# A change to a kernel

A Trainium2 kernel in Tile for eight cores. Each change is traced through the code before it is run; then its result is given, and at the end why.

## The inputs

From the reference program:

~~~python
kernel_name = 'mk_prb_d2_jaxref_r4_18b752'
~~~

The reference program's inputs, by name, type and shape, before any split over the cores:

~~~text
L0_attn_x: bfloat16 [8, 512, 256]
L0_attn_W_DKV: bfloat16 [256, 64]
L0_attn_W_UK: bfloat16 [64, 256]
L0_attn_W_UV: bfloat16 [64, 256]
L0_attn_W_UQ: bfloat16 [256, 256]
L0_attn_W_O: bfloat16 [256, 256]
L0_ffn_w1_w: bfloat16 [1024, 256]
L0_ffn_w1_s: bfloat16 [1024]
L0_ffn_w2_w: bfloat16 [1024, 256]
L0_ffn_w2_s: bfloat16 [1024]
L0_ffn_h1_w: bfloat16 [1024, 1024]
L0_ffn_h1_s: bfloat16 [1024]
L0_ffn_h2_w: bfloat16 [1024, 1024]
L0_ffn_h2_s: bfloat16 [1024]
L0_ffn_w3_w: bfloat16 [256, 1024]
L0_ffn_w3_s: bfloat16 [256]
L1_attn_Wqkv: bfloat16 [768, 256]
L1_attn_Wout: bfloat16 [256, 256]
L1_attn_Wpos: bfloat16 [16, 4]
L1_attn_coeffs: bfloat16 [4, 101]
L1_ffn_controller: bfloat16 [256, 16, 4]
L1_ffn_f1: bfloat16 [256, 16, 4, 64]
L1_ffn_f2: bfloat16 [16, 4, 64, 256]
L1_ffn_bias: bfloat16 [16, 4, 64]
~~~

## The kernel

This version passes the check below.

~~~python
import numpy as np
import ml_dtypes
import concourse.bass as bass
import concourse.tile as tile
from concourse import mybir
from concourse.replica_groups import get_cc_xor_peer_info
BF = mybir.dt.bfloat16
F32 = mybir.dt.float32
I32 = mybir.dt.int32
A = mybir.ActivationFunctionType
OP = mybir.AluOpType
AX = mybir.AxisListType
_SHIFT = 20.0
_SUM_MIN = 1e-25
_SUM_MAX = 1e30
_BIAS_MAX = 4.0
_BATCH = ("core_a", "core_b", "hbm")
def input_shard_spec():
    return {"L0_attn_x": (_BATCH, None, None)}
def _const_bf16():
    c = np.zeros((128, 128 + 128 + 1024 + 32), np.float32)
    p = np.arange(128)
    c[:, 0:128] = np.eye(128)
    c[:, 128:256] = (np.arange(128)[None, :] >= p[:, None])
    u = np.abs(np.arange(1024) - 511).astype(np.float32)
    idx = np.round((u / np.float32(511)) * np.float32(127))
    idx = np.clip(idx, 0, 127)
    c[:, 256:288] = (p[:, None] // 16 == np.arange(32)[None, :])
    c[:, 288:1312] = np.maximum(idx[None, :] - p[:, None], 0) * (p[:, None] < 101)
    return c.astype(ml_dtypes.bfloat16)
def _const_f32():
    p = np.arange(128)
    c = np.zeros((128, 20), np.float32)
    c[:, 0] = (p // 16) % 2 == 0
    c[:, 1] = (p // 16) % 2 == 1
    c[:, 2:18] = np.linspace(0.0, 1e-6, 16, dtype=np.float32)[None, :]
    c[:, 18] = p % 4 != 3
    c[:, 19] = 4.0 * (p % 4 == 3)
    return c
def kernel(tc: tile.TileContext, ins: dict, outs: list) -> None:
    nc = tc.nc
    out = outs[0]
    cb_d = nc.inline_tensor(_const_bf16(), name="cb_const")
    cf_d = nc.inline_tensor(_const_f32(), name="cf_const")
    b_scr = nc.dram_tensor("b_scr", [16, 1024], F32)
    e_scr = nc.dram_tensor("e_scr", [16, 1024], BF)
    i_scr = nc.dram_tensor("i_scr", [32, 64, 256], BF)
    with (
        tc.sbuf_pool(name="wts", bufs=1) as wp,
        tc.sbuf_pool(name="act", bufs=1) as ap,
        tc.sbuf_pool(name="rot", bufs=4) as rp,
        tc.psum_pool(name="psc", bufs=2) as psc,
        tc.psum_pool(name="pctx", bufs=1) as pctx,
        tc.psum_pool(name="pmm", bufs=3) as pmm,
    ):
        with tc.block(schedule_with_timeline_sim=True):
            def load2(name, d, cols, eng=nc.sync):
                t = wp.tile([128, 2, cols], BF, name=name)
                eng.dma_start(t[:], d.rearrange("(a p) c -> p a c", p=128))
                return t
            def loadT(name, d, rows_, cols):
                t = wp.tile([128, cols // 128, rows_], BF, name=name)
                nc.sync.dma_start_transpose(t[:], d)
                return t
            warm = rp.tile([128, 512], BF, name="warm", tag="P", bufs=6)
            nc.vector.memset(warm[:], 0.0)
            wps = pmm.tile([128, 512], F32, name="mm", tag="mm")
            for _ in range(19):
                nc.tensor.matmul(wps[:], warm[:, 0:128], warm[:], start=True, stop=True)
            x_sb = ap.tile([128, 4, 256], BF, name="x_sb")
            nc.sync.dma_start(x_sb[:], ins["L0_attn_x"][:, :, :].rearrange("o (t p) d -> p (o t) d", p=128))
            ca = wp.tile([128, 288], BF, name="ca")
            nc.scalar.dma_start(ca[:], cb_d[:, 0:288])
            ident, causal, blk = ca[:, 0:128], ca[:, 128:256], ca[:, 256:288]
            cf = wp.tile([128, 20], F32, name="cf")
            nc.scalar.dma_start(cf[:], cf_d[:, :])
            maskE, maskO = cf[:, 0:1], cf[:, 1:2]
            wdkv = load2("wdkv", ins["L0_attn_W_DKV"][:, :], 64, nc.scalar)
            wuq = load2("wuq", ins["L0_attn_W_UQ"][:, :], 256, nc.scalar)
            wuk = wp.tile([64, 256], BF, name="wuk")
            nc.scalar.dma_start(wuk[:], ins["L0_attn_W_UK"][:, :])
            wuv = wp.tile([64, 256], BF, name="wuv")
            nc.scalar.dma_start(wuv[:], ins["L0_attn_W_UV"][:, :])
            w1T = loadT("w1T", ins["L0_ffn_w1_w"][:, :], 1024, 256)
            w2T = loadT("w2T", ins["L0_ffn_w2_w"][:, :], 1024, 256)
            rows = wp.tile([64, 128], BF, name="rows")
            for i, k in enumerate(("L0_ffn_w1_s", "L0_ffn_w2_s", "L0_ffn_h1_s", "L0_ffn_h2_s")):
                nc.gpsimd.dma_start(rows[8 * i : 8 * i + 8, :], ins[k][:].rearrange("(m p) -> m p", p=128))
            nc.gpsimd.dma_start(
                rows[32:64, :], ins["L1_ffn_bias"][:, :, :].rearrange("e s f -> (e s f)").rearrange("(m p) -> m p", p=128)
            )
            coef = wp.tile([4, 101], BF, name="coef")
            nc.gpsimd.dma_start(coef[:], ins["L1_attn_coeffs"][:, :])
            wposT = wp.tile([4, 16], BF, name="wposT")
            nc.gpsimd.dma_start(wposT[:], ins["L1_attn_Wpos"][:, :].rearrange("h f -> f h"), allow_slow_non_contiguous=True)
            w3s = wp.tile([128, 256], BF, name="w3s")
            nc.gpsimd.dma_start(w3s[:], ins["L0_ffn_w3_s"][:].partition_broadcast(128))
            h1T = loadT("h1T", ins["L0_ffn_h1_w"][:, :], 1024, 1024)
            cm = wp.tile([128, 1024], BF, name="cm")
            nc.sync.dma_start(cm[:], cb_d[:, 288:1312])
            h2T = loadT("h2T", ins["L0_ffn_h2_w"][:, :], 1024, 1024)
            w3T = loadT("w3T", ins["L0_ffn_w3_w"][:, :], 256, 1024)
            wo = load2("wo", ins["L0_attn_W_O"][:, :], 256)
            wqkvT = loadT("wqkvT", ins["L1_attn_Wqkv"][:, :], 768, 256)
            woutT = loadT("woutT", ins["L1_attn_Wout"][:, :], 256, 256)
            ctrl = load2("ctrl", ins["L1_ffn_controller"][:, :, :].rearrange("d e s -> d (e s)"), 64)
            def mmt(shape, dt=F32):
                return pmm.tile(shape, dt, name="mm", tag="mm")
            nh = ap.tile([128, 4], F32, name="nh")
            nc.gpsimd.memset(nh[:], -0.5)
            def transpose4(src, dst, flipped=None):
                for c in range(2):
                    ps = mmt([128, 512], BF)
                    for t in range(4):
                        nc.tensor.transpose(ps[:, 128 * t : 128 * t + 128], src[:, t, 128 * c : 128 * c + 128], ident)
                    nc.vector.tensor_copy(dst[:, c, :], ps[:])
                    if flipped is not None:
                        nc.vector.tensor_copy(
                            flipped[:, c, :].rearrange("p (t k) -> p t k", t=4),
                            ps[:].rearrange("p (t k) -> p t k", t=4)[:, :, ::-1],
                        )
            rec = ap.tile([128, 128], F32, name="rec")
            cnt = ap.tile([128, 2], BF, name="cnt")
            def count_safe(layer):
                r = rec[:, 64 * layer : 64 * layer + 64]
                ok = rp.tile([128, 64], F32, name="ok", tag="ok", bufs=2)
                nc.vector.tensor_scalar(ok[:], r, 1.0 / _SUM_MAX, None, OP.is_ge)
                nc.vector.scalar_tensor_tensor(
                    ok[:], r, 1.0 / _SUM_MIN, ok[:], OP.is_le, OP.mult, accum_out=cnt[:, layer : layer + 1]
                )
            def unsafe_flag():
                ps = mmt([1, 1])
                nc.tensor.matmul(ps[:], cnt[:, 0:1], ones[:], start=True, stop=False)
                nc.tensor.matmul(ps[:], b_ok[:], ones[0:16, :], start=False, stop=False)
                nc.tensor.matmul(ps[:], cnt[:, 1:2], ones[:], start=False, stop=True)
                flag = ap.tile([1, 1], I32, name="flag")
                nc.vector.tensor_scalar(flag[:], ps[:], 2 * 8192 + 16 - 0.5, None, OP.is_lt)
                return flag
            def safe_attention(qT, keys, v_sb, ctx, causal_layer):
                band = wp.tile([128, 896], F32, name="band", tag="w1T")
                if causal_layer:
                    nc.gpsimd.memset(band[:, 0:384], 0.0)
                    nc.gpsimd.memset(band[:, 384:896], -1e30)
                    nc.vector.tensor_tensor(band[:, 384:512], causal, ident, OP.subtract)
                    nc.vector.tensor_scalar(band[:, 384:512], band[:, 384:512], -1e30, None, OP.mult)
                with tc.For_i(0, 4, 1) as qt:
                    qx = rp.tile([128, 2, 128], BF, name="qx", tag="t2", bufs=2)
                    nc.vector.tensor_copy(qx[:], qT[:, :, bass.ds(qt * 128, 128)])
                    for h in range(16):
                        c = h // 8
                        rows_, kx = keys(h)
                        if not causal_layer:
                            band = wp.tile([128, 896], F32, name="band", tag="w1T")
                            nc.sync.dma_start(band[:], bass.AP(b_scr, 1024 * h, [[1, 128], [1, 896]]))
                        sps = psc.tile([128, 2, 512], F32, name="sps", tag="sps")
                        nc.tensor.matmul(sps[:, 0, :], qx[rows_, c, :], kx, start=True, stop=True)
                        lgt = rp.tile([128, 512], F32, name="lgt", tag="th", bufs=2)
                        if causal_layer:
                            nc.vector.scalar_tensor_tensor(
                                lgt[:], sps[:, 0, :], 0.25, band[:, bass.ds(384 - qt * 128, 512)], OP.mult, OP.add
                            )
                        else:
                            for kt in range(4):
                                k_ = slice(128 * kt, 128 * kt + 128)
                                nc.vector.scalar_tensor_tensor(
                                    lgt[:, k_], sps[:, 0, k_], 0.25, band[:, bass.ds(384 - 128 * kt + qt * 128, 128)], OP.mult, OP.add
                                )
                        st = rp.tile([128, 4], F32, name="sst", tag="sst")
                        nc.vector.tensor_reduce(st[:, 0:1], lgt[:], AX.X, OP.max)
                        nc.vector.tensor_scalar(st[:, 1:2], st[:, 0:1], -1.0, None, OP.mult)
                        P = rp.tile([128, 512], BF, name="P", tag="P", bufs=6)
                        nc.scalar.activation(P[:], lgt[:], A.Exp, bias=st[:, 1:2], accum_out=st[:, 2:3])
                        nc.vector.reciprocal(st[:, 3:4], st[:, 2:3])
                        tps = mmt([128, 512], BF)
                        for kt in range(4):
                            nc.tensor.transpose(tps[:, 128 * kt : 128 * kt + 128], P[:, 128 * kt : 128 * kt + 128], ident)
                        PT = rp.tile([128, 512], BF, name="PT", tag="P", bufs=6)
                        nc.vector.tensor_copy(PT[:], tps[:])
                        ops = mmt([128, 16])
                        for kt in range(4):
                            nc.tensor.matmul(
                                ops[:], PT[:, 128 * kt : 128 * kt + 128], v_sb[:, kt, h, 0:16], start=kt == 0, stop=kt == 3
                            )
                        nc.vector.tensor_scalar(
                            ctx[:, bass.ds(qt, 1), 16 * h : 16 * h + 16].rearrange("p a d -> p (a d)"), ops[:], st[:, 3:4], None, OP.mult
                        )
            eps = wp.tile([128, 1], F32, name="eps")
            nc.gpsimd.memset(eps[:], 1e-5)
            shift = wp.tile([128, 1], F32, name="shift")
            nc.gpsimd.memset(shift[:], -_SHIFT)
            ones = wp.tile([128, 1], BF, name="ones")
            nc.gpsimd.memset(ones[:], 1.0)
            blkf = ap.tile([128, 8], F32, name="blkf")
            nc.vector.tensor_copy(blkf[:], blk[:, 0:8])
            sc = wp.tile([128, 64], F32, name="sc")
            ps = mmt([128, 64], BF)
            nc.tensor.transpose(ps[:], rows[:], ident[0:64, 0:64])
            nc.vector.tensor_copy(sc[:], ps[:])
            w1h = wp.tile([128, 8], F32, name="w1h")
            nc.vector.tensor_scalar(w1h[:], sc[:, 0:8], 0.5, None, OP.mult)
            s12 = wp.tile([128, 8], F32, name="s12")
            nc.vector.tensor_tensor(s12[:], w1h[:], sc[:, 8:16], OP.mult)
            h1s, h2s, ebias = sc[:, 16:24], sc[:, 24:32], sc[:, 32:64]
            xn0 = ap.tile([128, 4, 256], BF, name="xn0")
            xn0T = ap.tile([128, 2, 512], BF, name="xn0T")
            st0 = ap.tile([128, 4, 6], F32, name="st0")
            mv0 = ap.tile([128, 4, 2], F32, name="mv0")
            rs0 = ap.tile([128, 4], F32, name="rs0")
            for i in range(2):
                for t in (2 * i, 2 * i + 1):
                    nc.vector.bn_stats(st0[:, t, :], x_sb[:, t, :])
                    nc.vector.bn_aggr(mv0[:, t, :], st0[:, t, :])
                pair = rs0[:, 2 * i : 2 * i + 2]
                nc.scalar.activation(pair, mv0[:, 2 * i : 2 * i + 2, 1], A.Sqrt, bias=eps[:])
                nc.vector.reciprocal(pair, pair)
                for t, eng in ((2 * i, nc.vector), (2 * i + 1, nc.gpsimd)):
                    eng.tensor_scalar(xn0[:, t, :], x_sb[:, t, :], mv0[:, t, 0:1], rs0[:, t : t + 1], OP.subtract, OP.mult)
                tp = mmt([128, 2, 256], BF)
                for c in range(2):
                    for t in range(2):
                        nc.tensor.transpose(tp[:, c, 128 * t : 128 * t + 128], xn0[:, 2 * i + t, 128 * c : 128 * c + 128], ident)
                cp = nc.scalar.copy if i else nc.vector.tensor_copy
                cp(xn0T[:, :, 256 * i : 256 * i + 256], tp[:])
            qT = ap.tile([128, 2, 512], BF, name="qT", bufs=2)
            kE = ap.tile([128, 2, 512], BF, name="kE")
            kO = ap.tile([128, 2, 512], BF, name="kO")
            v_sb = ap.tile([128, 4, 16, 17], BF, name="v_sb", bufs=2)
            nc.gpsimd.memset(v_sb[:, :, :, 16:17], 1.0)
            ckvT = ap.tile([64, 512], BF, name="ckvT")
            ps = mmt([64, 512])
            for a in range(2):
                nc.tensor.matmul(ps[:], wdkv[:, a, :], xn0T[:, a, :], start=a == 0, stop=a == 1)
            nc.vector.tensor_copy(ckvT[:], ps[:])
            def qk0(c):
                ps = mmt([128, 512])
                for a in range(2):
                    nc.tensor.matmul(ps[:], wuq[:, a, 128 * c : 128 * c + 128], xn0T[:, a, :], start=a == 0, stop=a == 1)
                nc.scalar.copy(qT[:, c, :], ps[:])
                ps = mmt([128, 512])
                nc.tensor.matmul(ps[:], wuk[:, 128 * c : 128 * c + 128], ckvT[:], start=True, stop=True)
                nc.scalar.activation(kE[:, c, :], ps[:], A.Copy, scale=maskE)
                nc.vector.tensor_scalar(kO[:, c, :], ps[:], maskO, None, OP.mult)
            qk0(0)
            for t in range(2):
                ps = mmt([128, 2, 256])
                for i in range(2):
                    tt = 2 * t + i
                    nc.tensor.matmul(ps[:, i, :], ckvT[:, 128 * tt : 128 * tt + 128], wuv[:], start=True, stop=True)
                nc.vector.tensor_copy(v_sb[:, 2 * t : 2 * t + 2, :, 0:16], ps[:].rearrange("p t (h d) -> p t h d", h=16))
            ctx = ap.tile([128, 4, 256], BF, name="ctx", bufs=2)
            def score(dst, qT, kx, rows_, c, kt, q0, W):
                nc.tensor.matmul(
                    dst, kx[rows_, c, 128 * kt : 128 * kt + 128], qT[rows_, c, q0 : q0 + W], start=True, stop=True
                )
            def keys0(h):
                r = 32 * (h % 8 // 2)
                return slice(r, r + 32), (kO if h % 2 else kE)[r : r + 32, h // 8, :]
            def pv(cps, P, v_sb, kt, q0, heads, g, qts, first, last):
                for n, i in enumerate(heads):
                    for qt in qts:
                        nc.tensor.matmul(
                            cps[:, qt, i, :],
                            P(n)[:, 128 * qt - q0 : 128 * qt - q0 + 128],
                            v_sb[:, kt, 4 * g + i, :],
                            start=first and n == 0 and qt == qts[0],
                            stop=last and n == len(heads) - 1 and qt == qts[-1],
                            skip_group_check=True,
                        )
            def scores4(qT, kE, kO, g, kt, q0, W):
                sps = psc.tile([128, 2, 2, 256], F32, name="sps", tag="sps")
                for par, kx in enumerate((kE, kO)):
                    for j in range(2):
                        r = 64 * (g % 2) + 32 * j
                        score(sps[:, j, par, 0:W], qT, kx, slice(r, r + 32), g // 2, kt, q0, W)
                P = rp.tile([128, 2, 2, 256], BF, name="P", tag="P", bufs=6)
                e = nc.scalar.activation(P[:, :, :, 0:W], sps[:, :, :, 0:W], A.Exp, bias=shift[:], scale=0.25)
                return P, e
            def scores2(qT, kx, g, kt, q0, W):
                sps = psc.tile([128, 2, 512], F32, name="sps", tag="sps")
                for j in range(2):
                    r = 64 * (g % 2) + 32 * j
                    score(sps[:, j, 0:W], qT, kx, slice(r, r + 32), g // 2, kt, q0, W)
                P = rp.tile([128, 2, 512], BF, name="P", tag="P", bufs=6)
                e = nc.scalar.activation(P[:, :, 0:W], sps[:, :, 0:W], A.Exp, bias=shift[:], scale=0.25)
                return P, e
            def behind(ins, other):
                tc.add_manual_dep(
                    ins.ins,
                    other.ins.name,
                    mybir.DependencyInfo(mybir.DependencyClass.NoSync, mybir.DependencyReason.DATA),
                    reason="order on the engine",
                )
            def finish_group(cps, g, rec, ctx):
                rg = rec[:, 16 * g : 16 * g + 16].rearrange("p (t r) -> p t r", t=4)
                nc.vector.reciprocal(rg, cps[:, :, :, 16])
                nc.vector.tensor_tensor(
                    ctx[:, :, 64 * g : 64 * g + 64].rearrange("p t (r d) -> p t r d", r=4),
                    cps[:, :, :, 0:16],
                    rg.unsqueeze(3).to_broadcast([128, 4, 4, 16]),
                    OP.mult,
                )
            state = {}
            def l0_front(g, kt):
                W = 512 - 128 * kt
                q0 = 128 * kt
                out_ = []
                if W <= 256:
                    P, e = scores4(qT, kE, kO, g, kt, q0, W)
                    diag = P[:, :, :, 0:128].rearrange("p j k q -> p (j k) q")
                    nc.vector.tensor_tensor(diag, diag, causal.unsqueeze(1).to_broadcast([128, 4, 128]), OP.mult)
                    out_.append((lambda n: P[:, n // 2, n % 2, :], range(4)))
                else:
                    for par, kx in enumerate((kE, kO)):
                        P, e = scores2(qT, kx, g, kt, q0, W)
                        diag = P[:, :, 0:128]
                        nc.vector.tensor_tensor(diag, diag, causal.unsqueeze(1).to_broadcast([128, 2, 128]), OP.mult)
                        out_.append((lambda n, P=P: P[:, n, :], (par, 2 + par)))
                state["exp"] = e
                return out_
            def l0_back(g, kt, parts):
                if kt == 0:
                    state["cps"] = pctx.tile([128, 4, 4, 17], F32, name="cps", tag="cps")
                for n, (P, heads) in enumerate(parts):
                    pv(state["cps"], P, v_sb, kt, 128 * kt, heads, g, range(kt, 4), kt == 0 and n == 0, kt == 3)
                if kt == 3:
                    finish_group(state["cps"], g, rec[:, 0:64], ctx)
            hT = ap.tile([128, 8, 512], BF, name="hT")
            u1 = ap.tile([128, 8, 512], BF, name="u1")
            g1 = u1
            g2 = ap.tile([128, 8, 512], BF, name="g2", tag="hT")
            def ffn_in(m):
                if m % 2:
                    pair = psc.tile([128, 2, 512], F32, name="sps", tag="sps")
                    pa, pb = pair[:, 0, :], pair[:, 1, :]
                else:
                    pa, pb = mmt([128, 512])[:], mmt([128, 512])[:]
                for w, p_ in ((w1T, pa), (w2T, pb)):
                    for a in range(2):
                        nc.tensor.matmul(p_, w[:, a, 128 * m : 128 * m + 128], xn0T[:, a, :], start=a == 0, stop=a == 1)
                th = rp.tile([128, 512], F32, name="th", tag="th", bufs=2)
                nc.scalar.activation(th[:], pa, A.Tanh, scale=w1h[:, m : m + 1])
                t2 = rp.tile([128, 512], F32, name="t2", tag="t2", bufs=2)
                nc.vector.scalar_tensor_tensor(t2[:], th[:], 1.0, pa, OP.add, OP.mult)
                nc.vector.scalar_tensor_tensor(hT[:, m, :], pb, s12[:, m : m + 1], t2[:], OP.mult, OP.mult)
            def ffn_h1(m):
                ps = mmt([128, 512])
                for a in range(8):
                    nc.tensor.matmul(ps[:], h1T[:, a, 128 * m : 128 * m + 128], hT[:, a, :], start=a == 0, stop=a == 7)
                nc.vector.tensor_scalar(u1[:, m, :], ps[:], h1s[:, m : m + 1], None, OP.mult)
            b_ok = wp.tile([16, 1], BF, name="b_ok")
            E = wp.tile([128, 16, 896], BF, name="E")
            At = wp.tile([101, 16], BF, name="At")
            e_sb = ap.tile([16, 1024], BF, name="e_sb", tag="xn1F")
            def bias_rows(i):
                psb = mmt([16, 512])
                nc.tensor.matmul(psb[:], At[:], cm[0:101, 512 * i : 512 * i + 512], start=True, stop=True)
                return psb
            def position_bias():
                psA = mmt([101, 16])
                nc.tensor.matmul(psA[:], coef[:], wposT[:], start=True, stop=True)
                nc.vector.tensor_scalar(At[:], psA[:], 1.0 / 127.0, None, OP.mult)
                lim = wp.tile([16, 2], F32, name="lim")
                for i in range(2):
                    ps = bias_rows(i)
                    e_ = e_sb[:, 512 * i : 512 * i + 512]
                    nc.vector.tensor_reduce(lim[:, i : i + 1], ps[:], AX.X, OP.max, apply_absolute_value=True)
                    tb = rp.tile([16, 512], BF, name="tb", tag="tb", bufs=1)
                    nc.scalar.activation(e_, ps[:], A.Exp)
                    nc.vector.tensor_scalar(tb[:], ps[:], cf[0:16, 19:20], None, OP.mult)
                    nc.vector.scalar_tensor_tensor(e_, e_, cf[0:16, 18:19], tb[:], OP.mult, OP.add)
                nc.vector.tensor_scalar(lim[:, 1:2], lim[:, 1:2], _BIAS_MAX, None, OP.is_le)
                nc.vector.scalar_tensor_tensor(b_ok[:], lim[:, 0:1], _BIAS_MAX, lim[:, 1:2], OP.is_le, OP.mult)
                nc.sync.dma_start(e_scr[:, :], e_sb[:])
                nc.sync.dma_start(E[:], bass.AP(e_scr, 0, [[1, 128], [1024, 16], [1, 896]]))
            def store_bias():
                b_sb = ap.tile([16, 1024], F32, name="b_sb", tag="x1")
                for i in range(2):
                    nc.vector.tensor_copy(b_sb[:, 512 * i : 512 * i + 512], bias_rows(i)[:])
                nc.sync.dma_start(b_scr[:, :], b_sb[:])
            def load_f1(tag):
                t = wp.tile([128, 2, 4096], BF, name="f1", tag=tag)
                nc.sync.dma_start(
                    t[:], ins["L1_ffn_f1"][:, :, :, :].rearrange("d e s f -> d (e s f)").rearrange("(a p) c -> p a c", p=128)
                )
                return t
            f2 = wp.tile([128, 32, 256], BF, name="f2")
            nc.sync.dma_start(
                f2[:], ins["L1_ffn_f2"][:, :, :, :].rearrange("e s f d -> (e s f) d").rearrange("(a p) d -> p a d", p=128)
            )
            w3x = w3T
            nc.gpsimd.tensor_tensor(w3x[:], w3T[:], w3s[:].unsqueeze(1).to_broadcast([128, 8, 256]), OP.mult)
            quads = [(g, kt) for g in range(4) for kt in range(4)]
            parts = {}
            for m in range(8):
                ffn_in(m)
                if m == 1:
                    parts[0] = l0_front(*quads[0])
                if m == 3:
                    qk0(1)
                if m == 5:
                    parts[1] = l0_front(*quads[1])
                    l0_back(*quads[0], parts[0])
            for i in range(2, 17):
                if i < 16:
                    parts[i] = l0_front(*quads[i])
                l0_back(*quads[i - 1], parts[i - 1])
                if i >= 4 and i % 2 == 0:
                    ffn_h1(i // 2 - 2)
                if i == 4:
                    position_bias()
            ffn_h1(7)
            for m in range(4):
                gelu = nc.scalar.activation(g1[:, 2 * m : 2 * m + 2, :], u1[:, 2 * m : 2 * m + 2, :], A.Gelu)
                behind(gelu, state["exp"])
            count_safe(0)
            def turn_ctx(ctx):
                ctxT = ap.tile([128, 2, 512], BF, name="ctxT")
                transpose4(ctx, ctxT)
                return ctxT
            def ffn_h2(hf, ms):
                cols = slice(256 * hf, 256 * hf + 256)
                for m in ms:
                    ps = mmt([128, 256])
                    for a in range(8):
                        nc.tensor.matmul(ps[:], h2T[:, a, 128 * m : 128 * m + 128], g1[:, a, cols], start=a == 0, stop=a == 7)
                    state["gelu"] = nc.scalar.activation(g2[:, m, cols], ps[:], A.Gelu, scale=h2s[:, m : m + 1])
            class Layer1:
                def __init__(self, ctxT):
                    self.ctxT = ctxT
                    self.x1 = ap.tile([128, 4, 256], F32, name="x1")
                    self.xn1 = ap.tile([128, 4, 256], BF, name="xn1")
                    self.xn1T = ap.tile([128, 2, 512], BF, name="xn1T", tag="xn0T")
                    self.xn1F = ap.tile([128, 2, 512], BF, name="xn1F", tag="xn1F")
                    self.st = ap.tile([128, 4, 6], F32, name="st1")
                    self.mv = ap.tile([128, 4, 2], F32, name="mv1")
                    self.rs = ap.tile([128, 4], F32, name="rs1")
                    self.qT = ap.tile([128, 2, 512], BF, name="qT", bufs=2)
                    self.kM = ap.tile([128, 8, 2, 512], BF, name="kM")
                    self.v = ap.tile([128, 4, 16, 17], BF, name="v_sb", bufs=2)
                    nc.gpsimd.memset(self.v[:, :, :, 16:17], 1.0)
                    self.ctx = ap.tile([128, 4, 256], BF, name="ctx", bufs=2)
                    self.lg = ap.tile([64, 32, 16], F32, name="lg")
                    self.mx = ap.tile([64, 32], F32, name="mx")
                    self.perm = ap.tile([64, 512], BF, name="perm")
                    self.permT = ap.tile([128, 4, 64], BF, name="permT")
                    self.R = wp.tile([128, 4, 8, 64], BF, name="R", tag="w1T")
                    self.S = wp.tile([128, 4, 4, 128], BF, name="S", tag="w2T")
                    self.selT = None
                def norm(self, hf):
                    x1, xn1, st, mv, rs = self.x1, self.xn1, self.st, self.mv, self.rs
                    for i in range(2):
                        t = 2 * hf + i
                        ts_ = slice(128 * t, 128 * t + 128)
                        ps = mmt([128, 256])
                        for c in range(2):
                            nc.tensor.matmul(ps[:], self.ctxT[:, c, ts_], wo[:, c, :], start=c == 0, stop=False)
                        for a in range(8):
                            nc.tensor.matmul(ps[:], g2[:, a, ts_], w3x[:, a, :], start=False, stop=a == 7)
                        nc.vector.tensor_tensor(x1[:, t, :], ps[:], x_sb[:, t, :], OP.add)
                        nc.vector.bn_stats(st[:, t, :], x1[:, t, :])
                        nc.vector.bn_aggr(mv[:, t, :], st[:, t, :])
                        nc.vector.tensor_scalar(rs[:, t : t + 1], mv[:, t, 1:2], 1e-5, None, OP.add)
                        nc.gpsimd.tensor_tensor(rs[:, t : t + 1], rs[:, t : t + 1], nh[:, 0:1], OP.pow)
                        nc.vector.tensor_scalar(
                            xn1[:, t, :], x1[:, t, :], mv[:, t, 0:1], rs[:, t : t + 1], OP.subtract, OP.mult
                        )
                def turn(self, hf):
                    for i in range(2):
                        t = 2 * hf + i
                        ts_ = slice(128 * t, 128 * t + 128)
                        tp = mmt([128, 2, 128], BF)
                        for c in range(2):
                            nc.tensor.transpose(tp[:, c, :], self.xn1[:, t, 128 * c : 128 * c + 128], ident)
                        nc.scalar.copy(self.xn1T[:, :, ts_], tp[:])
                        nc.vector.tensor_copy(self.xn1F[:, :, ts_], tp[:, :, ::-1])
                def keys(self, h):
                    return slice(0, 128), self.kM[:, h % 8, h // 8, :]
                def qkv(self, hf):
                    cols = slice(256 * hf, 256 * hf + 256)
                    for c in range(2):
                        ps = mmt([128, 2, 256])
                        for which in (1, 0):
                            o = 256 * which + 128 * c
                            for a in range(2):
                                nc.tensor.matmul(
                                    ps[:, which, :],
                                    wqkvT[:, a, o : o + 128],
                                    self.xn1T[:, a, cols],
                                    start=a == 0,
                                    stop=a == 1,
                                )
                        kT = rp.tile([128, 256], BF, name="kT", tag="kT", bufs=2)
                        nc.vector.tensor_copy(
                            kT[:].rearrange("p (t k) -> p t k", t=2), ps[:, 1, :].rearrange("p (t k) -> p t k", t=2)[:, :, ::-1]
                        )
                        for m in range(8):
                            if m < 4:
                                nc.vector.tensor_scalar(self.kM[:, m, c, cols], kT[:], blkf[:, m : m + 1], None, OP.mult)
                            else:
                                nc.gpsimd.tensor_scalar(self.kM[:, m, c, cols], kT[:], blkf[:, m : m + 1], 0.0, OP.mult, OP.add)
                        nc.scalar.copy(self.qT[:, c, cols], ps[:, 0, :])
                    ps = mmt([128, 2, 256])
                    for i in range(2):
                        t = 2 * hf + i
                        for a in range(2):
                            nc.tensor.matmul(
                                ps[:, i, :], self.xn1F[:, a, 128 * t : 128 * t + 128], wqkvT[:, a, 512:768], start=a == 0, stop=a == 1
                            )
                    nc.vector.tensor_copy(
                        self.v[:, 2 * hf : 2 * hf + 2, :, 0:16], ps[:].rearrange("p t (h d) -> p t h d", h=16)
                    )
                def choose(self, hf):
                    gs = slice(16 * hf, 16 * hf + 16)
                    lg, mx, perm, permT, R, S = self.lg, self.mx, self.perm, self.permT, self.R, self.S
                    ps = mmt([64, 256])
                    for a in range(2):
                        nc.tensor.matmul(
                            ps[:], ctrl[:, a, :], self.xn1T[:, a, 256 * hf : 256 * hf + 256], start=a == 0, stop=a == 1
                        )
                    nc.vector.tensor_tensor(
                        lg[:, gs, :],
                        ps[:].rearrange("e (g t) -> e g t", t=16),
                        cf[0:64, 2:18].unsqueeze(1).to_broadcast([64, 16, 16]),
                        OP.add,
                    )
                    nc.vector.tensor_reduce(mx[:, gs], lg[:, gs, :], AX.X, OP.max)
                    nc.vector.tensor_tensor(
                        perm[:, 256 * hf : 256 * hf + 256].rearrange("e (g t) -> e g t", t=16),
                        lg[:, gs, :],
                        mx[:, gs].unsqueeze(2).to_broadcast([64, 16, 16]),
                        OP.is_equal,
                    )
                    t2_ = slice(2 * hf, 2 * hf + 2)
                    psP = mmt([128, 2, 64], BF)
                    for i in range(2):
                        t = 2 * hf + i
                        nc.tensor.transpose(psP[:, i, :], perm[:, 128 * t : 128 * t + 128], ident[0:64, 0:64])
                    nc.vector.tensor_copy(permT[:, t2_, :], psP[:])
                    for g in range(8):
                        eng = nc.vector if hf else nc.gpsimd
                        eng.tensor_scalar(R[:, t2_, g, :], permT[:, t2_, :], blkf[:, g : g + 1], 0.0, OP.mult, OP.add)
                def gather(self, t, c):
                    if self.selT is None:
                        self.selT = ap.tile([128, 2, 64, 32], BF, name="selT", tag="u1")
                    ps = mmt([128, 8, 64])
                    nc.tensor.matmul(ps[:], self.xn1[:, t, 128 * c : 128 * c + 128], self.R[:, t, :, :], start=True, stop=True)
                    nc.vector.tensor_copy(self.selT[:, c, :, 8 * t : 8 * t + 8], ps[:].rearrange("p g e -> p e g"))
                def spread(self, t):
                    ps = mmt([128, 4, 128], BF)
                    for q in range(4):
                        nc.tensor.transpose(
                            ps[:, q, :], self.R[:, t, 2 * q : 2 * q + 2, :].rearrange("p g e -> p (g e)"), ident
                        )
                    nc.vector.tensor_copy(self.S[:, t, :, :], ps[:])
                def experts_in(self, b, q):
                    if b == 0 and q == 0:
                        self.innerT = ap.tile([128, 32, 32], BF, name="innerT")
                    if q == 0:
                        self.pin = mmt([128, 16, 32])
                    ps = self.pin
                    for pr in range(4 * q, 4 * q + 4):
                        for half in range(2):
                            es = 2 * (16 * b + pr) + half
                            for a in range(2):
                                nc.tensor.matmul(
                                    ps[64 * half : 64 * half + 64, pr, :],
                                    self.f1[:, a, 64 * es : 64 * es + 64],
                                    self.selT[:, a, es, :],
                                    start=a == 0,
                                    stop=a == 1,
                                )
                    if q == 3:
                        tmp = rp.tile([128, 16, 32], BF, name="itmp", tag="itmp", bufs=2)
                        nc.vector.tensor_tensor(
                            tmp[:], ps[:], ebias[:, 16 * b : 16 * b + 16].unsqueeze(2).to_broadcast([128, 16, 32]), OP.add
                        )
                        nc.vector.tensor_scalar(self.innerT[:, 16 * b : 16 * b + 16, :], tmp[:], 0.0, None, OP.max)
                def experts_out(self, cp):
                    if cp == 0:
                        self.inter = ap.tile([128, 8, 2, 256], BF, name="inter", tag="u1")
                    inter = self.inter
                    if cp >= 0:
                        pst = [mmt([128, 2, 256]) for _ in range(2)]
                        for c2 in range(2):
                            for j in range(4):
                                for half in range(2):
                                    pr = 4 * (2 * cp + c2) + j
                                    nc.tensor.matmul(
                                        pst[half][32 * j : 32 * j + 32, c2, :],
                                        self.innerT[64 * half : 64 * half + 64, pr, :],
                                        f2[64 * half : 64 * half + 64, pr, :],
                                        start=True,
                                        stop=True,
                                        skip_group_check=True,
                                    )
                        for half in range(2):
                            nc.vector.tensor_copy(inter[:, 2 * cp : 2 * cp + 2, half, :], pst[half][:])
                    if cp % 2 == 0:
                        return
                    if cp == 1:
                        self.inter2 = wp.tile([128, 16, 256], BF, name="inter2")
                    hf = cp // 2
                    iv = i_scr[:, :, :].rearrange("g (c j h) d -> j g c h d", c=8, j=4)
                    for j in range(4):
                        nc.sync.dma_start(iv[j, :, 4 * hf : 4 * hf + 4], inter[32 * j : 32 * j + 32, 4 * hf : 4 * hf + 4, :, :])
                    for gp in range(2):
                        p0 = 64 * gp + 32 * hf
                        nc.sync.dma_start(
                            self.inter2[p0 : p0 + 32, :, :],
                            i_scr[:, :, :].rearrange("(n a) e d -> a e n d", a=2)[gp, 32 * hf : 32 * hf + 32],
                        )
                def moe_steps(self):
                    for hf in range(2):
                        for t in (2 * hf, 2 * hf + 1):
                            for c in range(2):
                                yield lambda t=t, c=c: self.gather(t, c)
                    for b in range(2):
                        for q in range(4):
                            yield lambda b=b, q=q: self.experts_in(b, q)
                    for cp in range(4):
                        yield lambda cp=cp: self.experts_out(cp)
                    for t in range(4):
                        yield lambda t=t: self.spread(t)
                def scatter(self, t):
                    if t == 0:
                        self.ctxT = ap.tile([128, 2, 512], BF, name="ctxT")
                        self.fin = [mmt([128, 2, 256]) for _ in range(2)]
                    for q in range(4):
                        nc.tensor.matmul(
                            self.fin[t // 2][:, t % 2, :],
                            self.S[:, t, q, :],
                            self.inter2[:, 4 * t + q, :],
                            start=t % 2 == 0 and q == 0,
                            stop=False,
                            skip_group_check=True,
                        )
                def out_project(self, c):
                    ps = mmt([128, 512], BF)
                    for t in range(4):
                        nc.tensor.transpose(ps[:, 128 * t : 128 * t + 128], self.ctx[:, t, 128 * c : 128 * c + 128], ident)
                    nc.vector.tensor_copy(self.ctxT[:, c, :], ps[:])
                    for t in range(4):
                        nc.tensor.matmul(
                            self.fin[t // 2][:, t % 2, :],
                            self.ctxT[:, c, 128 * t : 128 * t + 128],
                            woutT[:, c, :],
                            start=False,
                            stop=c == 1 and t % 2 == 1,
                            skip_group_check=True,
                        )
                def result(self):
                    for t in range(2):
                        nc.vector.tensor_tensor(
                            res[:, 2 * t : 2 * t + 2, :], self.fin[t][:], self.x1[:, 2 * t : 2 * t + 2, :], OP.add
                        )
                def scored(self, dst, g, first, n, kt, q0, W, after=None, eng=nc.vector):
                    sps = psc.tile([128, n, W], F32, name="sps", tag="sps")
                    off = 384 - 128 * kt + q0
                    for i in range(n):
                        rows_, kx = self.keys(4 * g + first + i)
                        nc.tensor.matmul(
                            sps[:, i, :],
                            kx[:, 128 * kt : 128 * kt + 128],
                            self.qT[rows_, g // 2, q0 : q0 + W],
                            start=i * W % 512 == 0,
                            stop=first + i < 3,
                            skip_group_check=True,
                        )
                    m = min(n, 3 - first)
                    if m < n:
                        nc.tensor.matmul(
                            sps[:, m, :], ident, E[:, 4 * g + 3, off : off + W], start=False, stop=True, skip_group_check=True
                        )
                    e = nc.scalar.activation(dst, sps[:], A.Exp, bias=shift[:], scale=0.25)
                    if after is not None:
                        behind(e, after)
                    h0 = 4 * g + first
                    eng.tensor_tensor(dst[:, 0:m, :], dst[:, 0:m, :], E[:, h0 : h0 + m, off : off + W], OP.mult)
                def early(self, g, kt, after):
                    self.scored(paa[:, g, kt, :, :], g, 0, 4, kt, 0, 256, after)
                def front(self, g, kt, part):
                    if kt < 2:
                        P = rp.tile([128, 4, 256], BF, name="P", tag="P", bufs=6)
                        self.scored(P[:], g, 0, 4, kt, 256, 256)
                    else:
                        P = rp.tile([128, 2, 512], BF, name="P", tag="P", bufs=6)
                        eng = nc.gpsimd if part == 0 and kt == 2 and 0 < g < 3 else nc.vector
                        self.scored(P[:], g, 2 * part, 2, kt, 0, 512, None, eng)
                    return lambda n: P[:, n, :]
                def back(self, g, kt, part, P):
                    if kt == 0:
                        self.cps = pctx.tile([128, 4, 4, 17], F32, name="cps", tag="cps")
                        for k in range(2):
                            pv(self.cps, lambda n: paa[:, g, k, n, :], self.v, k, 0, range(4), g, range(2), k == 0, False)
                    if kt < 2:
                        pv(self.cps, P, self.v, kt, 256, range(4), g, range(2, 4), False, False)
                    else:
                        pv(self.cps, P, self.v, kt, 0, (2 * part, 2 * part + 1), g, range(4), False, kt == 3 and part == 1)
                    if kt == 3 and part == 1:
                        finish_group(self.cps, g, rec[:, 64:128], self.ctx)
            res = ap.tile([128, 4, 256], BF, name="res", tag="xn0")
            paa = wp.tile([128, 4, 2, 4, 256], BF, name="paa", tag="h1T")
            l1 = Layer1(turn_ctx(ctx))
            ffn_h2(0, range(8))
            l1.norm(0)
            ffn_h2(1, range(4))
            l1.turn(0)
            ffn_h2(1, range(4, 6))
            l1.qkv(0)
            ffn_h2(1, range(6, 8))
            l1.f1 = load_f1("h2T")
            last_gelu = state["gelu"]
            l1.early(0, 0, last_gelu)
            l1.early(0, 1, last_gelu)
            l1.norm(1)
            l1.choose(0)
            l1.turn(1)
            l1.early(1, 0, last_gelu)
            l1.early(1, 1, last_gelu)
            l1.choose(1)
            l1.qkv(1)
            l1.early(2, 0, last_gelu)
            l1.early(2, 1, last_gelu)
            steps = l1.moe_steps()
            for kt in range(2):
                l1.early(3, kt, last_gelu)
                for _ in range(2):
                    next(steps)()
            units = [(g, kt, part) for g in range(4) for kt in range(4) for part in range(1 + kt // 2)]
            for i, u in enumerate(units):
                parts[u] = l1.front(*u)
                if i:
                    l1.back(*units[i - 1], parts[units[i - 1]])
                step = next(steps, None) if i else None
                if step:
                    step()
            for t in range(4):
                l1.scatter(t)
            l1.out_project(0)
            l1.back(*units[-1], parts[units[-1]])
            l1.out_project(1)
            l1.result()
            count_safe(1)
            flag = unsafe_flag()
            every = wp.tile([128, 4, 8, 256], BF, name="every", tag="h2T")
            for t in range(4):
                for r in range(2):
                    nc.gpsimd.memset(every[:, t, 4 * r : 4 * r + 4, :], 0.0)
        unsafe = nc.values_load(flag[0:1, 0:1], min_val=0, max_val=1)
        with tc.If(unsafe > 0, preferred_fallthrough_block=False):
            ctx_s = ap.tile([128, 4, 256], BF, name="ctx", bufs=2)
            safe_attention(qT, keys0, v_sb, ctx_s, True)
            store_bias()
            again = Layer1(turn_ctx(ctx_s))
            again.f1 = load_f1("h1T")
            for hf in range(2):
                again.norm(hf)
                again.turn(hf)
                again.qkv(hf)
                again.choose(hf)
            for step in again.moe_steps():
                step()
            safe_attention(again.qT, again.keys, again.v, again.ctx, False)
            for t in range(4):
                again.scatter(t)
            for c in range(2):
                again.out_project(c)
            again.result()
        lands = [every[:, t, :, :] for t in range(4)]
        with tc.collective(replica_groups=[list(range(8))], shared_outs=[every[:]], sems=4) as cc:
            for arm in tc.SwitchCoreId([mybir.EngineType.Pool]):
                rank = arm.logical % 8
                base = arm.logical - rank
                if rank:
                    to = get_cc_xor_peer_info(arm.logical, rank, node_id_4=arm.node_id_4)
                    for t in range(4):
                        cc.remote_dma(
                            lands[t][:, rank, :],
                            res[:, t, :],
                            remote_sem=cc.sems[t],
                            pid=to.peer_pid,
                            routing_id=to.peer_routing_id,
                            dma_engine_mask=to.peer_dma_mask,
                        )
                else:
                    cc.wait_entry_barrier(synchronizes=[every[:]])
                    total = sum(
                        get_cc_xor_peer_info(base + r, r, node_id_4=arm.node_id_4).peer_dma_mask.bit_count() for r in range(1, 8)
                    )
                    for t in range(4):
                        cc.wait_inc(cc.sems[t], total, acquire=[lands[t]])
        for t in range(4):
            o = out[:, 128 * t : 128 * t + 128, :].rearrange("r p d -> p r d")
            nc.scalar.dma_start(o[:, 0:1, :], res[:, t : t + 1, :])
            nc.sync.dma_start(o[:, 1:8, :], lands[t][:, 1:8, :])
~~~

## The check

Each version is built for the chip and then run in the instruction-level simulator with its race detector on. The run must end, and the outputs must be finite and agree with the reference within bounds. A version can fail by a data race, a semaphore race, a deadlock, NaN or inf, wrong values, a read of memory that it has not written, or a refusal by the build. The simulator fills memory that was never written with NaN and refuses most reads of bytes that still belong to an earlier tile. Tile gives a tile its slot at its first write; tiles of one tag take their slots in the order in which the code first writes them, while other ready work may be reordered; a deadlock over slots is found when the kernel is built.

## Change 1, to the kernel above

~~~diff
--- before.py
+++ after.py
@@ -595,19 +595,17 @@
                                     )
                         for half in range(2):
                             nc.vector.tensor_copy(inter[:, 2 * cp : 2 * cp + 2, half, :], pst[half][:])
-                    if cp % 2 == 0:
-                        return
-                    if cp == 1:
+                    if cp == 0:
                         self.inter2 = wp.tile([128, 16, 256], BF, name="inter2")
-                    hf = cp // 2
                     iv = i_scr[:, :, :].rearrange("g (c j h) d -> j g c h d", c=8, j=4)
+                    c2_ = slice(2 * cp, 2 * cp + 2)
                     for j in range(4):
-                        nc.sync.dma_start(iv[j, :, 4 * hf : 4 * hf + 4], inter[32 * j : 32 * j + 32, 4 * hf : 4 * hf + 4, :, :])
+                        nc.sync.dma_start(iv[j, :, c2_], inter[32 * j : 32 * j + 32, c2_, :, :])
                     for gp in range(2):
-                        p0 = 64 * gp + 32 * hf
+                        p0 = 64 * gp + 16 * cp
                         nc.sync.dma_start(
-                            self.inter2[p0 : p0 + 32, :, :],
-                            i_scr[:, :, :].rearrange("(n a) e d -> a e n d", a=2)[gp, 32 * hf : 32 * hf + 32],
+                            self.inter2[p0 : p0 + 16, :, :],
+                            i_scr[:, :, :].rearrange("(n a) e d -> a e n d", a=2)[gp, 16 * cp : 16 * cp + 16],
                         )
                 def moe_steps(self):
                     for hf in range(2):
@@ -621,6 +619,10 @@
                         yield lambda cp=cp: self.experts_out(cp)
                     for t in range(4):
                         yield lambda t=t: self.spread(t)
+                    yield from self.scatter_steps()
+                def scatter_steps(self):
+                    for t in range(4):
+                        yield lambda t=t: self.scatter(t)
                 def scatter(self, t):
                     if t == 0:
                         self.ctxT = ap.tile([128, 2, 512], BF, name="ctxT")
@@ -634,25 +636,27 @@
                             stop=False,
                             skip_group_check=True,
                         )
-                def out_project(self, c):
-                    ps = mmt([128, 512], BF)
-                    for t in range(4):
-                        nc.tensor.transpose(ps[:, 128 * t : 128 * t + 128], self.ctx[:, t, 128 * c : 128 * c + 128], ident)
-                    nc.vector.tensor_copy(self.ctxT[:, c, :], ps[:])
-                    for t in range(4):
+                def out_project(self, c, hf):
+                    ps = mmt([128, 256], BF)
+                    for i in range(2):
+                        nc.tensor.transpose(
+                            ps[:, 128 * i : 128 * i + 128], self.ctx[:, 2 * hf + i, 128 * c : 128 * c + 128], ident
+                        )
+                    cp = nc.scalar.copy if hf and c else nc.vector.tensor_copy
+                    cp(self.ctxT[:, c, 256 * hf : 256 * hf + 256], ps[:])
+                    for t in (2 * hf, 2 * hf + 1):
                         nc.tensor.matmul(
-                            self.fin[t // 2][:, t % 2, :],
+                            self.fin[hf][:, t % 2, :],
                             self.ctxT[:, c, 128 * t : 128 * t + 128],
                             woutT[:, c, :],
                             start=False,
                             stop=c == 1 and t % 2 == 1,
                             skip_group_check=True,
                         )
-                def result(self):
-                    for t in range(2):
-                        nc.vector.tensor_tensor(
-                            res[:, 2 * t : 2 * t + 2, :], self.fin[t][:], self.x1[:, 2 * t : 2 * t + 2, :], OP.add
-                        )
+                def result(self, hf):
+                    nc.vector.tensor_tensor(
+                        res[:, 2 * hf : 2 * hf + 2, :], self.fin[hf][:], self.x1[:, 2 * hf : 2 * hf + 2, :], OP.add
+                    )
                 def scored(self, dst, g, first, n, kt, q0, W, after=None, eng=nc.vector):
                     sps = psc.tile([128, n, W], F32, name="sps", tag="sps")
                     off = 384 - 128 * kt + q0
@@ -717,31 +721,33 @@
             l1.turn(1)
             l1.early(1, 0, last_gelu)
             l1.early(1, 1, last_gelu)
-            l1.choose(1)
             l1.qkv(1)
             l1.early(2, 0, last_gelu)
             l1.early(2, 1, last_gelu)
+            l1.choose(1)
             steps = l1.moe_steps()
             for kt in range(2):
                 l1.early(3, kt, last_gelu)
                 for _ in range(2):
                     next(steps)()
             units = [(g, kt, part) for g in range(4) for kt in range(4) for part in range(1 + kt // 2)]
+            many = [1] * 4 + [2] * 4 + [1, 0] * 4 + [1] * 8
             for i, u in enumerate(units):
                 parts[u] = l1.front(*u)
                 if i:
                     l1.back(*units[i - 1], parts[units[i - 1]])
-                step = next(steps, None) if i else None
-                if step:
-                    step()
-            for t in range(4):
-                l1.scatter(t)
-            l1.out_project(0)
+                for _ in range(many[i]):
+                    step = next(steps, None)
+                    if step:
+                        step()
+            l1.out_project(0, 0)
+            l1.out_project(0, 1)
             l1.back(*units[-1], parts[units[-1]])
-            l1.out_project(1)
-            l1.result()
             count_safe(1)
             flag = unsafe_flag()
+            for hf in range(2):
+                l1.out_project(1, hf)
+                l1.result(hf)
             every = wp.tile([128, 4, 8, 256], BF, name="every", tag="h2T")
             for t in range(4):
                 for r in range(2):
@@ -758,14 +764,16 @@
                 again.turn(hf)
                 again.qkv(hf)
                 again.choose(hf)
-            for step in again.moe_steps():
+            steps = list(again.moe_steps())
+            for step in steps[:-4]:
                 step()
             safe_attention(again.qT, again.keys, again.v, again.ctx, False)
-            for t in range(4):
-                again.scatter(t)
-            for c in range(2):
-                again.out_project(c)
-            again.result()
+            for step in steps[-4:]:
+                step()
+            for hf in range(2):
+                for c in range(2):
+                    again.out_project(c, hf)
+                again.result(hf)
         lands = [every[:, t, :, :] for t in range(4)]
         with tc.collective(replica_groups=[list(range(8))], shared_outs=[every[:]], sems=4) as cc:
             for arm in tc.SwitchCoreId([mybir.EngineType.Pool]):
~~~

### Trace

1. Hunks in order.
 - `experts_out`: the early return goes. `inter2` is made at `cp == 0`. Each call writes two c-blocks of `i_scr` and reads 16 rows per `gp` into `inter2`.
 - `moe_steps`: four scatter steps are appended.
 - `out_project(c, hf)`: a half-width `mm` tile, two transposes, one copy (ScalarE for hf=1, c=1), two matmuls into `fin[hf]`.
 - `result(hf)`: one half of `res`.
 - Main: `choose(1)` moves after `early(2, *)`; `many` paces the steps; `out_project(0, *)` stands before the last `back`; `count_safe`/`unsafe_flag` stand before `out_project(1, *)`.
 - `If` body: the step list is split at -4 around `safe_attention`.

2. DRAM indices of `experts_out`. In `iv`, e = 8c + 2j + h. With `c2_ = slice(2 * cp, 2 * cp + 2)`:
 - cp=0: c = 0,1, so e = 0..15.
 - cp=1: c = 2,3, so e = 16..31.
 - cp=3: c = 6,7, so e = 48..63.

 The four j and two h fill every e of the range, for all 32 groups. The read takes `[gp, 16 * cp : 16 * cp + 16]` of "a e n d", that is e = 16cp..16cp+15, exactly what this call wrote. Shapes: the store moves [32,2,2,256] on both sides, the load [16,16,256] on both sides.

3. Does `inter2` become complete, at the right partitions? `p0 = 64 * gp + 16 * cp` gives 0,16,32,48 for gp=0 and 64,80,96,112 for gp=1, 16 rows each: all 128. Partition 64a+e holds expert e of group 2n+a. `spread` transposes `R[:, t, 2q:2q+2, :]`, whose flattened column is 64·(g%2)+e, so S uses the same row order. `inter2[:, 4 * t + q, :]` is n = 4t+q, the pair of groups 8t+2q and 8t+2q+1. Consistent.

4. Is the source written first? `inter[:, 2cp:2cp+2, half, :]` is copied from `pst[half]` for both halves just above the stores, and c2 and j fill `pst` over 4×32 partitions. The stores read the same `c2_` blocks. Only bytes already written are read.

5. Is the store-to-load pair through `i_scr` ordered? Two DMAs on sync, the second reading what the first wrote, are not ordered by the queue; the Trainium skill's DMA page demands a wait on the first one's completion semaphore. No semaphore is written here; all code is under Tile, which tracks RAW, WAR and WAW from access history and emits the waits. The `i_scr` APs name the same tensor, and the load overlaps all four stores of its call. Store cp+1 covers other e, so no hazard with load cp exists; even a coarse tracker only adds a forward edge. In the `If` body the second layer rewrites `i_scr` later, again by tracked access.

6. Step count. `moe_steps`: 8 gathers, 8 `experts_in`, 4 `experts_out`, 4 spreads, 4 scatters = 28. The `early(3, kt)` loop takes 4, leaving 24. Units: 4·(1+1+2+2) = 24. `many` has 4+4+8+8 = 24 entries and sums to 4+8+4+8 = 24. So:
 - i=0..3: gathers of t=2,3.
 - i=4..7: `experts_in`, two each.
 - i=8,10,12,14: `experts_out(0..3)`.
 - i=16..19: `spread(0..3)`.
 - i=20..23: `scatter(0..3)`.

 Nothing is left over and nothing is out of order.

7. Does the moved `choose(1)` leave a reader early? Its outputs are `R[:, 2:4]`. The first reader is `gather(2, 0)` at i=0, after it in code. The steps taken beside `early(3)` are gathers of t=0,1, which read R from `choose(0)`. Its input `xn1T[:, a, 256:512]` comes from `turn(1)`. `qkv(1)` reads nothing from `choose`.

8. `mm` slots, three banks. From `scatter(0)` the tile `fin[0]` holds one; `fin[1]` takes one at `scatter(2)`. Does any tile between need more than remains? After i=19 no step besides scatter uses `mm`; `scored` uses `psc` and `pv` uses `pctx`. Before that, the tiles of `experts_out` and `spread` are freed by vector copies that do not depend on `fin`. Order in the third slot afterwards: ps of (0,0), ps of (0,1), the flag's [1,1], ps of (1,0), ps of (1,1).
 - (0,0) and (0,1) read `ctx` columns 0..127, groups 0 and 1, finished many units earlier.
 - The flag needs `cnt[:, 1:2]`, hence the last `finish_group`, which needs `cps` and P.
 - The flag tile is released by the `tensor_scalar` that reads it; (1,0) follows.

 No holder of the third slot waits on a later tile, so no cycle forms. `fin[0]` is freed by `result(0)`.

9. `pin` is held over four `experts_in` calls; at two per unit it spans i=4,5 then i=6,7, and no other `mm` tile is created between.

10. Accumulation in `fin`. Each tile is [128,2,256] fp32 = 2 KiB, one full bank. `start=t % 2 == 0 and q == 0` clears the bank's bits once; `scatter(1)` and `scatter(3)` find clear bits and overwrite, then add, as the PSUM page of the Trainium skill describes. Could `scatter(1)` run ahead of `scatter(0)`'s start? Its S slice is produced later by `spread(1)`, both need all of `inter2`, and code order sets priority; Tile's dependencies are at bank level. The intervening units write other banks. `out_project` has `start=False` and adds to addresses that the scatters wrote.

11. Out-projection indices. For hf=1, c=1: transposes of `ctx[:, 2]` and `ctx[:, 3]`, columns 128..255, into ps columns 0..255; copy into `ctxT[:, 1, 256:512]`; matmuls for t=2,3 read 256..383 and 384..511 into `self.fin[1][:, 0/1, :]`. For hf=0 the range is 0..255 with `fin[0]`. All four quarters of `ctxT` are written before they are read. The c=1 calls follow the last `back`, which ends groups 2 and 3. `nc.scalar.copy` reads bf16 PSUM and writes bf16 SBUF, legal for ScalarE.

12. `ctxT` has one slot. The tile from `turn_ctx` is last read in `norm(1)`, long before the new one's first write in `out_project(0, 0)`.

13. `result(0)` on VectorE reads bank `fin[0]` while TensorE may write `fin[1]` and ps: separate banks, so no collision. `result(0)` needs the (1,0) matmuls into the same tile, a tracked dependency. Both halves fill `res` before the collective.

14. `If` body. Listing the generator only makes lambdas with bound `t`, `c`, `b`, `q`, `cp`. `steps[:-4]` ends after `spread(3)`; the scatters run after `safe_attention`, so `fin` is not held through its loop, whose `tps` and `ops` need `mm` slots. Then (0,0), (1,0), result 0, (0,1), (1,1), result 1: at most two `fin` and one ps.

15. `inter2`, `inter` and `selT` keep their tags and sizes. `inter` enters tag `u1` at `experts_out(0)`, after the last `experts_in` read `selT`. SBUF does not grow.

16. Weighing: no step found a fault. The riskiest new access is the per-`cp` load of `i_scr` into 16 rows of `inter2`; it is closed by `c2_ = slice(2 * cp, 2 * cp + 2)` matching `16 * cp : 16 * cp + 16`, with Tile's tracked order. Next is `fin` held inside the unit loop, closed by the absence of other `mm` tiles after i=19. The forecast is a pass.

Verdict before the run: it passes the check (chance of passing: 90 in 100).

### Result

The version passed the check.

## Why change 1 passed

A near version deadlocked:

~~~text
concourse.bass_interp.DeadlockException: Deadlock detected!
Tile mm_3047 (needed by I-3018, BassTileLoopBlock from kernel.py::146) is waiting for a slot of tag 'mm' (without tag= or offset=, a tile's tag is its name) of pool 'pmm' (bufs=3); only 2 of that tag's slots are held (by mm_2999, mm_3000), but this control-flow block can't start until as many are free as its body uses.
If the tiles on a line above must be live at the same time, raise bufs= for their tag or give some of them another tag.
Core 0, ins I-3481, InstMatmult from kernel.py::640 deadlocked waiting for instruction I-3171, InstTensorScalarPtr from kernel.py::184 to complete in instruction I-3481
[cut]
~~~

From that version to this one:

~~~diff
--- before.py
+++ after.py
@@ -620,4 +620,6 @@
                     for t in range(4):
                         yield lambda t=t: self.spread(t)
+                    yield from self.scatter_steps()
+                def scatter_steps(self):
                     for t in range(4):
                         yield lambda t=t: self.scatter(t)
@@ -763,7 +765,10 @@
                 again.qkv(hf)
                 again.choose(hf)
-            for step in again.moe_steps():
+            steps = list(again.moe_steps())
+            for step in steps[:-4]:
                 step()
             safe_attention(again.qT, again.keys, again.v, again.ctx, False)
+            for step in steps[-4:]:
+                step()
             for hf in range(2):
                 for c in range(2):
~~~

The easiest place to break is the recompute under `tc.If(unsafe > 0`. `moe_steps` now ends with four scatters, and `scatter(0)` makes `self.fin`, two `mm` tiles that only `result` releases. The `result` calls come after `out_project`, which transposes `self.ctx`, and `safe_attention` writes `ctx` inside `tc.For_i(0, 4, 1)`. That loop body takes `mm` tiles for the transposes of `P` (`tps`) and for `ops`.

`for step in steps[:-4]:` stops after `spread(3)`. The scatters run from `for step in steps[-4:]:` after the loop, so `fin` is not held when the loop must start.

The near version ran all of `again.moe_steps()` before `safe_attention`. Its message names a `BassTileLoopBlock` waiting for `mm_3047` while two of the three slots are held by `mm_2999` and `mm_3000`; these are `fin`, the only two `mm` tiles that the steps before the loop leave unreleased. The message states the rule: a control-flow block cannot start until as many slots are free as its body uses. The blocked `InstMatmult` I-3481, from line 640, is the transpose in `out_project`; it waits for I-3171, from line 184, which is 38 lines below the loop's line 146 and is one of the loop's `ctx` writes. The cycle is loop, `fin`, `result`, `ctx`, loop. Tile found it while building, so that version gives no program. The main path has no such loop between scatter and `result`.

On a chip. No chip run of this version is shown, and a pass in the simulator leaves that open.

The trace in hindsight. The forecast was right, and step 14 decided it: it says `fin` "is not held through its loop, whose `tps` and `ops` need `mm` slots", which is the cycle the near version shows.

Step 11 has one false phrase: "the last `back`, which ends groups 2 and 3". Each group has 6 units, so group 2 ends with `units[17]`, handled at i=18; the last `back`, of `units[23]`, ends group 3 only. The conclusion stands, since both precede the c=1 calls.

Step 10 gives one reason that does not hold. Tile's bank-level dependencies do order `scatter(1)` behind `scatter(0)`: two TensorE accesses to one PSUM bank of one tile get queue order. But each scatter reads four of the 16 columns of `inter2`, not all of it. What is left of the step is the order in which the code issues the scatters, kept on the queue by the bank-level dependencies.

The other counts recompute: 28 steps, 24 after the first 4, `many` summing to 24, 16 experts per `experts_out`. The pass settles the doubts of step 5 on `i_scr` order and step 8 on `mm` slots as far as the check sees. Step 16 ranked the `i_scr` load first and `fin` in the main path's unit loop second; it did not list the slots of the `tc.For_i` loop, where the near version failed.

To carry over. When steps that take PSUM tiles move into a generator shared by two paths, check on each path whether a tile held until a later result spans a control-flow block whose body needs slots of the same tag and produces that result's input.
